# A change to a kernel

A Trainium2 kernel in Tile. Each change is traced through the code before it is run; then its result is given, and at the end why.

## The inputs

From the reference program:

~~~python
kernel_name = 'mk_gnn_resnorm_d1_gnn_r8_91c47e'
~~~

The reference program's inputs, by name, type and shape:

~~~text
x: float32 [6250, 128]
src: int32 [106250]
dst: int32 [106250]
edge_attr_64: float32 [106250, 64]
edge_weight: float32 [106250]
node_vec: float32 [6250]
L0_gnn_time_w: float32 [32]
L0_gnn_time_b: float32 [32]
L0_gnn_Wq1: float32 [128, 128]
L0_gnn_bq1: float32 [128]
L0_gnn_Wk1: float32 [128, 128]
L0_gnn_bk1: float32 [128]
L0_gnn_Wv1: float32 [128, 128]
L0_gnn_bv1: float32 [128]
L0_gnn_We1: float32 [96, 128]
L0_gnn_Ws1: float32 [128, 128]
L0_gnn_bs1: float32 [128]
L0_gnn_Wq2: float32 [128, 128]
L0_gnn_bq2: float32 [128]
L0_gnn_Wk2: float32 [128, 128]
L0_gnn_bk2: float32 [128]
L0_gnn_Wv2: float32 [128, 128]
L0_gnn_bv2: float32 [128]
L0_gnn_We2: float32 [96, 128]
L0_gnn_Ws2: float32 [128, 128]
L0_gnn_bs2: float32 [128]
L0_gnn_bn_g: float32 [128]
L0_gnn_bn_b: float32 [128]
~~~

## The kernel

This version passes the check below. Parts that the changes do not touch are left out, as marked.

~~~python
from contextlib import ExitStack
import concourse.bass as bass
import concourse.tile as tile
from concourse import mybir
from concourse._compat import with_exitstack
F32 = mybir.dt.float32
I32 = mybir.dt.int32
AF = mybir.ActivationFunctionType
OP = mybir.AluOpType
AX = mybir.AxisListType
P = 128
D = 128
H = 2
C = D // H
MSG = 64
TD = 32
ED = TD + MSG
# ... lines 18 to 34 left out
T = 8
CE = T * P
NN = P // H
NQ = 4
GN = NN // NQ
GH = P // NQ
QE = CE // NQ
NC = 104
NG = NQ * NC
EW = ED + 1
BITS = 8
PAD = 1 << 13
EC = ED + 2 * BITS
FW = 1 + D + EC
APART = 2.0 ** 120
# ... lines 50 to 55 stand in the diff
            time_w, time_b, conv1, conv2, bn_g, bn_b, out):
    nc = tc.nc
    N = x.shape[0]
    E = src.shape[0]
    NB = -(-N // P)
    NP = NB * P
    NF = N // P
    NR = N - NF * P
    EP = next(p for p in range(P, 0, -1) if E % p == 0)
    EC = E // EP
    G = E // GE + NB
    const = ctx.enter_context(tc.tile_pool(name="const", bufs=1))
    dram = ctx.enter_context(tc.tile_pool(name="dram", bufs=1, space=bass.MemoryType.DRAM))
# ... lines 69 to 80 left out
    before = const.tile([P, P], F32, name="before")
    nc.vector.tensor_scalar(before, jp, 0.0, None, op0=OP.is_gt)
# ... lines 83 to 87 left out
    nc.vector.tensor_scalar(row1, row, 1.0, None, op0=OP.add)
    def bcast(name, ap, n):
        t = const.tile([P, n], F32, name=name)
        nc.sync.dma_start(t, bass.AP(tensor=ap.tensor, offset=ap.offset, ap=[[0, P], [1, n]]))
# ... lines 92 to 96 left out
    order = ctx.enter_context(ExitStack())
    op = order.enter_context(tc.tile_pool(name="order", bufs=1))
# ... lines 99 to 115 left out
    for c, w in ((1, conv1), (2, conv2)):
# ... lines 117 to 120 left out
        for i, m in enumerate("kvs"):
            nc.sync.dma_start(wkvs[:, i, :], w["W" + m])
            b = w["b" + m]
            nc.sync.dma_start(bkvs[:, i, :], bass.AP(tensor=b.tensor, offset=b.offset, ap=[[0, P], [1, D]]))
# ... lines 125 to 128 left out
        nc.vector.tensor_scalar(bqs, bq, 1.0 / C ** 0.5, None, op0=OP.mult)
        wt[c] = (wq, bqs, wkvs, bkvs, we)
    tw = bcast("tw", time_w, TD)
    tb = bcast("tb", time_b, TD)
# ... lines 133 to 149 left out
    nc.vector.tensor_scalar(lo1, lo_i, 1.0, None, op0=OP.add)
    srcf = op.tile([EP, EC], F32, name="srcf")
    nc.vector.tensor_copy(srcf, srci)
    with tc.tile_pool(name="ow", bufs=2) as ow, tc.tile_pool(name="ops", bufs=1, space=bass.MemoryType.PSUM) as ops:
        per = op.tile([EP, NB], F32, name="per")
        for b in range(NB):
            oh = ow.tile([EP, EC], F32, name="oh")
            nc.vector.tensor_scalar(oh, hi, float(b), None, op0=OP.is_equal, op1=OP.add, accum_out=per[:, b:b + 1])
# ... lines 158 to 162 left out
        nc.vector.tensor_scalar(ng_i, tot, float(GE - 1), None, op0=OP.add)
# ... lines 164 to 168 left out
        nc.vector.tensor_tensor_scan(sgi, ones[:, :NB], ng, 0.0, OP.mult, OP.add)
# ... lines 170 to 172 left out
        nc.vector.scalar_tensor_tensor(off, sg[:EP], float(GE), pre, op0=OP.mult, op1=OP.add)
# ... lines 174 to 177 left out
        for b in range(NB):
            nc.vector.scalar_tensor_tensor(blk, gi, sg[:, b:b + 1], blk, op0=OP.is_ge, op1=OP.add)
        rows = const.tile([P, G], I32, name="rows")
        nc.vector.tensor_scalar(rows, blk, float(P), row, op0=OP.mult, op1=OP.add)
        same = const.tile([P, G], F32, name="same")
# ... lines 183 to 185 left out
        nc.vector.tensor_scalar(fresh, same, 1.0, -LOWEST, op0=OP.subtract, op1=OP.mult)
        posf = op.tile([EP, EC], F32, name="posf")
        nc.vector.memset(posf, -1.0)
        for b in range(NB):
# ... lines 190 to 192 left out
            nc.vector.tensor_tensor_scan(run, ones[:EP, 0:1].to_broadcast([EP, EC]), oh, off[:, b:b + 1],
                                         OP.mult, OP.add)
# ... lines 195 to 218 left out
    with tc.tile_pool(name="pw", bufs=2) as pw, tc.tile_pool(name="pps", bufs=2, space=bass.MemoryType.PSUM) as pps:
# ... lines 220 to 229 left out
    with tc.tile_pool(name="rw", bufs=3) as rwp:
        for j0 in range(0, EC, ecols):
# ... lines 232 to 237 left out
            for j in range(ecols):
                s = nc.gpsimd.indirect_dma_start(
                    out=rec_d, out_offset=bass.IndirectOffsetOnAxis(ap=pos[:, j0 + j:j0 + j + 1], axis=0),
# ... lines 241 to 246 left out
    def encode(r, kv, work):
        def t3(name):
            return work.tile([P, GT, TD], F32, name=name)
        shape = [P, GT, TD]
# ... lines 251 to 256 left out
        nc.vector.tensor_scalar(k, arg, INV_2PI, ROUND, op0=OP.mult, op1=OP.add)
        nc.vector.tensor_scalar(k, k, ROUND, None, op0=OP.subtract)
        for part in (PI_A, PI_B, PI_C):
            nc.vector.scalar_tensor_tensor(arg, k, -part, arg, op0=OP.mult, op1=OP.add)
# ... lines 261 to 263 left out
        nc.vector.tensor_scalar(h, z, COS[-1], None, op0=OP.mult)
        for a in COS[-2:0:-1]:
            nc.vector.scalar_tensor_tensor(h, h, a, z, op0=OP.add, op1=OP.mult)
        nc.scalar.activation(r[:, :, :TD], h, AF.Copy, bias=COS[0])
    def conv(c, kv_d, qt_d, agg_d):
        we = wt[c][4]
        w = 2 * D + (c == 1)
        with ExitStack() as cs:
            load = cs.enter_context(tc.tile_pool(name=f"load{c}", bufs=3))
            work = cs.enter_context(tc.tile_pool(name=f"work{c}", bufs=3))
            state = cs.enter_context(tc.tile_pool(name=f"state{c}", bufs=2))
            p_tr = cs.enter_context(tc.tile_pool(name=f"p_tr{c}", bufs=3, space=bass.MemoryType.PSUM))
            p_s = cs.enter_context(tc.tile_pool(name=f"p_s{c}", bufs=2, space=bass.MemoryType.PSUM))
            p_pt = cs.enter_context(tc.tile_pool(name=f"p_pt{c}", bufs=2, space=bass.MemoryType.PSUM))
            p_av = cs.enter_context(tc.tile_pool(name=f"p_av{c}", bufs=1, space=bass.MemoryType.PSUM))
            m = state.tile([P, H], F32, name="m")
            nc.vector.memset(m, LOWEST)
            den = state.tile([P, H], F32, name="den")
            nc.vector.memset(den, 0.0)
            acc = state.tile([P, H, C], F32, name="acc")
            nc.vector.memset(acc, 0.0)
            def front(g):
                rowsg = rows[:, g:g + 1]
                eat = load.tile([ED, GE], F32, name="eat")
                if c == 1:
                    r = load.tile([P, GT, TD + RW], F32, name="r")
                    nc.sync.dma_start(r[:, :, TD:], rec_d[g * GE:(g + 1) * GE, :].rearrange("(t p) d -> p t d", p=P))
# ... lines 291 to 294 left out
                qt = load.tile([P, P], F32, name="qt")
                nc.gpsimd.indirect_dma_start(out=qt, out_offset=None, in_=qt_d,
                                             in_offset=bass.IndirectOffsetOnAxis(ap=rowsg, axis=0))
                kv = load.tile([P, GT, w], F32, name="kv")
                for t in range(GT):
                    nc.gpsimd.indirect_dma_start(out=kv[:, t, :], out_offset=None, in_=kv_d,
                                                 in_offset=bass.IndirectOffsetOnAxis(ap=srcs[:, g, t:t + 1], axis=0))
# ... lines 302 to 323 left out
                nc.vector.tensor_scalar(mask, pd, row1, MASKED, op0=OP.not_equal, op1=OP.mult)
                return qt, kve, kt, mask
            def back(g, qt, kve, kt, mask):
                nonlocal m, den, acc
                rowsg = rows[:, g:g + 1]
                s = work.tile([P, H, GE], F32, name="s")
                top = work.tile([P, H], F32, name="top")
                for h in range(H):
                    ps = p_s.tile([P, GE], F32, name="ps")
                    nc.tensor.matmul(ps, qt[h * C:(h + 1) * C, :], kt[h * C:(h + 1) * C, :], start=True, stop=True)
                    nc.vector.tensor_tensor_reduce(s[:, h, :], ps, mask, 1.0, MASKED, OP.add, OP.max,
                                                   top[:, h:h + 1])
                mp = work.tile([P, H], F32, name="mp")
                nc.vector.tensor_scalar(mp, m, same[:, g:g + 1], fresh[:, g:g + 1], op0=OP.mult, op1=OP.add)
# ... lines 338 to 348 left out
                for h in range(H):
                    nc.scalar.activation(s[:, h, :], s[:, h, :], AF.Exp, bias=neg[:, h:h + 1],
                                         accum_out=sums[:, h:h + 1])
# ... lines 352 to 360 left out
                den = state.tile([P, H], F32, name="den")
# ... lines 362 to 364 left out
                acc = state.tile([P, H, C], F32, name="acc")
                nc.vector.tensor_mul(acc, old, keep[:, :, None].to_broadcast([P, H, C]))
                nc.vector.tensor_add(acc, acc, pv)
                inv = work.tile([P, H], F32, name="inv")
                nc.vector.tensor_scalar(inv, den, 1e-30, None, op0=OP.max)
                nc.vector.reciprocal(inv, inv)
                res = work.tile([P, D], F32, name="res")
                nc.vector.tensor_mul(res.rearrange("p (h c) -> p h c", h=H), acc,
                                     inv[:, :, None].to_broadcast([P, H, C]))
                nc.gpsimd.indirect_dma_start(out=agg_d, out_offset=bass.IndirectOffsetOnAxis(ap=rowsg, axis=0),
                                             in_=res, in_offset=None)
# ... lines 376 to 380 left out
    with ExitStack() as bs:
        one = bs.enter_context(tc.tile_pool(name="bn1", bufs=1))
        pw = bs.enter_context(tc.tile_pool(name="bnw", bufs=2))
        pps = bs.enter_context(tc.tile_pool(name="bnp", bufs=2, space=bass.MemoryType.PSUM))
# ... lines 385 to 395 left out
        nc.vector.tensor_reduce(mu, hT[:, :N], AX.X, OP.add)
        nc.vector.tensor_scalar(mu, mu, 1.0 / N, None, op0=OP.mult)
# ... lines 398 to 400 left out
        nc.scalar.activation(sq, hT[:, :N], AF.Square, accum_out=var)
        nc.vector.tensor_scalar(var, var, 1.0 / N, EPS, op0=OP.mult, op1=OP.add)
# ... lines 403 to 413 left out
    with tc.tile_pool(name="ln", bufs=2) as ln:
        nb = 7
        for b0 in range(0, NB, nb):
# ... lines 417 to 422 left out
            mean = ln.tile([P, nb], F32, name="mean")[:, :n]
            nc.vector.tensor_reduce(mean, y, AX.X, OP.add)
            nc.vector.tensor_scalar(mean, mean, 1.0 / D, None, op0=OP.mult)
            nc.vector.tensor_sub(y, y, mean[:, :, None].to_broadcast(shape))
# ... lines 427 to 429 left out
            nc.vector.tensor_reduce(var, sq, AX.X, OP.add)
            nc.vector.tensor_scalar(var, var, 1.0 / D, EPS, op0=OP.mult, op1=OP.add)
# ... lines 432 to 441 left out
def load_features(nc, pl, x, node_vec):
    N = x.shape[0]
# ... lines 444 to 463 left out
def room(nc, pl, const, c, w, brief=None):
    wq, wk = ((brief or const).tile([P, D], F32, name=f"{name}{c}") for name in ("fwq", "fwk"))
    web, ws = (const.tile([P, D], F32, name=f"{name}{c}") for name in ("fwe", "fws"))
    bq, bk = (const.tile([P, 1], F32, name=f"{name}{c}") for name in ("fbq", "fbk"))
    nc.gpsimd.memset(web[:32], 0.0)
    pl.raw[c] = (wq, wk, web, bq, bk)
    pl.web[c] = web
    pl.ws[c] = ws
    return ((wq, w["Wq"]), (wk, w["Wk"]), (web[P - EW:P - 1], w["We"]), (bq, w["bq"].rearrange("(p a) -> p a", a=1)),
            (bk, w["bk"].rearrange("(p a) -> p a", a=1)), (web[P - 1:], w["bv"].rearrange("(a d) -> a d", a=1)),
# ... lines 474 to 478 left out
def broadcast(nc, const, name, ap, n):
    t = const.tile([P, n], F32, name=name)
    nc.sync.dma_start(t, bass.AP(tensor=ap.tensor, offset=ap.offset, ap=[[0, P], [1, n]]))
# ... lines 482 to 492 left out
def matrices(nc, pl, c, const, bank, brief=None):
    wq, wk, web, bq, bk = pl.raw[c]
    turned = []
    for i, w in enumerate((wq, wk, web)):
        pt = bank()
# ... lines 498 to 508 left out
    for i, kt in enumerate((wkt, wett)):
        for h in range(H):
            r = slice(h * C, (h + 1) * C)
            pm = bank()
# ... lines 513 to 515 left out
            pb = bank()
            nc.tensor.matmul(pb[:, 0:1], kt[r, :], bq[r, :], start=True, stop=True)
            b = const.tile([P, 1], F32, name=f"fb{c}{h}{i}")
            nc.vector.tensor_scalar(b, pb[:, 0:1], -1.0 / C ** 0.5, None, op0=OP.mult)
# ... lines 520 to 523 left out
def codes(nc, pl, const, mw, bank):
# ... lines 525 to 528 left out
    nc.vector.tensor_scalar(cn[:, ED:ED + BITS], bits, 0.0, APART, op0=OP.not_equal, op1=OP.mult)
    nc.vector.tensor_scalar(cn[:, ED + BITS:EC], bits, 0.0, APART, op0=OP.is_equal, op1=OP.mult)
    pt = bank()
# ... lines 532 to 534 left out
def tables(nc, pl, c, fT, b0, work, bank):
    o = work.tile([P, GE, H, 2], F32, name="fo", tag="fo", bufs=1)
    for i, (a, b) in enumerate(pl.mats[c]):
        pg = bank()
        pl.step = nc.tensor.matmul(pg, a, fT, start=True, stop=True)
        if i == 2 * H:
# ... lines 541 to 543 left out
        elif i < H:
            nc.scalar.activation(o[:, :, i, 0], pg, AF.Identity, bias=b)
        else:
            nc.vector.scalar_tensor_tensor(
                o[:, :, i - H, 1].rearrange("p (b n) -> p b n", n=P), pg.rearrange("p (b n) -> p b n", n=P), b,
                pl.code[:, None, :].to_broadcast([P, GE // P, P]), op0=OP.add, op1=OP.add)
        if i == 2 * H - 1:
# ... lines 551 to 569 left out
def ordered(ctx: ExitStack, tc: tile.TileContext, pl, x, dst, edge_attr_64, conv2, bn_g, bn_b, out):
    nc = tc.nc
    N = x.shape[0]
# ... lines 573 to 575 left out
    ident, wv, web, tw, tb = pl.ident, pl.wv, pl.web, pl.tw, pl.tb
    const = ctx.enter_context(tc.tile_pool(name="fconst", bufs=1))
    dram = ctx.enter_context(tc.tile_pool(name="fdram", bufs=1, space=bass.MemoryType.DRAM))
    h_d = dram.tile([N + NN, D], F32, name="h_d")
    hn_d = dram.tile([N, D], F32, name="hn_d")
    at_round = [0]
    stats = const.tile([P, -(-N // GE), 6], F32, name="fstats")
    res_d = dram.tile([NP, D], F32, name="res_d")
    enc_d = dram.tile([NC, P, T * TD], F32, name="enc_d")
    et_d = dram.tile([NC, EC, CE], F32, name="et_d")
    xT = pl.xT = const.tile([P, NP], F32, name="fxT")
    def bounds(j):
        return max(0, N - GN * (NG - j)), min(N - GN if j % NQ else N - NN, GN * j)
# ... lines 589 to 597 left out
    def targets():
# ... lines 599 to 601 left out
        for i in range(1, NQ):
            nc.vector.tensor_scalar(lane[:, 2:3], lane[:, 0:1], GH * i - 0.5, -float(GH), op0=OP.is_gt, op1=OP.mult)
# ... lines 604 to 611 left out
        pg = pl.bank().rearrange("p (i c) -> p i c", c=P)
# ... lines 613 to 616 left out
        nc.vector.tensor_scalar(none, pg[:, 1, :NC], float(H), own, op0=OP.mult, op1=OP.is_le)
        nc.vector.tensor_scalar(target, pg[:, 0, :NC], float(H), own, op0=OP.mult, op1=OP.add)
        nc.vector.scalar_tensor_tensor(target, none, float(P), target, op0=OP.mult, op1=OP.add)
    AHEAD = 4
    SINGLE, LATE = 43, 85
    def encoded(j):
        return j - 3 if SINGLE <= j < LATE else j - 2
    RAW = 6
    hidden = list(range(-(-N // GE)))
    def conv(c, extra, first_blocks=None):
        cs = ExitStack()
        load = cs.enter_context(tc.tile_pool(name=f"fload{c}", bufs=6 if c else AHEAD + 3))
        work = cs.enter_context(tc.tile_pool(name=f"fwork{c}", bufs=2))
        small = cs.enter_context(tc.tile_pool(name=f"fsmall{c}", bufs=3))
# ... lines 631 to 638 stand in the diff
        outgoing = []
        def send(n=1):
            for _ in range(min(n, len(outgoing))):
                to, rows = outgoing.pop(0)
                nc.sync.dma_start(to, rows)
        groups = [slice(g * GH, (g + 1) * GH) for g in range(NQ)]
        norm = [None, None, None]
        done = []
        def fetch(k):
            s = ch[k] = Plan()
            s.behind = ch.get(k - 1)
            if c:
                send()
            s.nb = []
            for j in range(NQ * k, NQ * k + NQ):
# ... lines 654 to 660 stand in the diff
            else:
                e0 = k * CE + whole * P
                nc.vector.memset(f[:, whole:], 0.0)
                nc.sync.dma_start(f[:, :whole, attr], edge_attr_64[k * CE:e0, :].rearrange("(t p) d -> p t d", p=P))
                nc.sync.dma_start(f[:E - e0, whole, attr], edge_attr_64[e0:, :])
            if c:
                nc.vector.memset(f[:, :, D + EW:1 + D + EW], 1.0)
            else:
                bits = small.tile([P, T, BITS], I32, name="fbits")
                nc.vector.tensor_tensor(bits, pl.dsts[:, :, k:k + 1].to_broadcast([P, T, BITS]),
                                        pl.bitm[:, None, :].to_broadcast([P, T, BITS]), OP.bitwise_and)
                nc.vector.tensor_scalar(f[:, :, D + EW:D + EW + BITS], bits, 0.0, None, op0=OP.is_equal)
                nc.vector.tensor_scalar(f[:, :, D + EW + BITS:], bits, float(NN), None, op0=OP.min)
            s.tab = load.tile([P, NN * H, 2], F32, name="ftab")
            for g, r in enumerate(groups):
                nc.sync.dma_start(s.tab[:, r], pl.tab_d[c][:, bass.ds(s.nb[g], GN)].rearrange("p n h w -> p (n h) w"))
            if c == 0:
                s.skip = load.tile([P, NN], F32, name="fsk", bufs=AHEAD + 4)
                nc.sync.dma_start(s.skip, pl.skip_d[:, bass.ds(s.nb[0], NN)])
            if c:
                s.z = load.tile([P, T, TD], F32, name="fz", bufs=AHEAD)
# ... lines 682 to 688 stand in the diff
            f = ch[k].f
            for t in rows:
                if k == NC - 1 and t > whole:
                    continue
                row = nc.gpsimd.indirect_dma_start(
                    out=f[:, t, (1 if c else 0):1 + D], out_offset=None, in_=(h_d[:N, :] if k < RAW else hn_d) if c else pl.xv_d,
                    in_offset=bass.IndirectOffsetOnAxis(ap=pl.srcs[:, t, k:k + 1], axis=0))
                if behind is not None:
                    tc.add_manual_dep(row.ins, behind.ins.name, together, reason="the row gathers of a chunk keep TensorE's pace")
                    behind = None
        shape = [P, T, TD]
        def lead(k):
            return 3 if c else AHEAD
        def yield_first(bring):
            if not c:
                bring(range(T))
                return
            bring(range(5))
            bring(range(5, T), pl.step)
            first_blocks()
        def hide(n):
            step = None
            for b0 in hidden[:n]:
                step = put_rows(hn_d, b0, *turned_rows(b0, small.tile([P, GE // P, P], F32, name="fhn", bufs=4)))
            del hidden[:n]
            return step
        args, turned = [], []
        def encode(k):
            s = ch[k]
            if not args:
                args.append(work.tile([P, 2, T, TD], F32, name="farg"))
            arg = args[0][:, len(args) - 1]
            args.append(k)
            rel = work.tile([P, T], F32, name="frel")
# ... lines 723 to 726 left out
            nc.vector.tensor_scalar(turn, arg, INV_2PI, 0.25, op0=OP.mult, op1=OP.add)
            nc.vector.tensor_scalar(turn, turn, ROUND, ROUND, op0=OP.add, op1=OP.subtract)
            for part in (PI_A, PI_B, PI_C):
                nc.vector.scalar_tensor_tensor(arg, turn, -part, arg, op0=OP.mult, op1=OP.add)
            nc.vector.tensor_scalar(arg, arg, -3 * HALF_PI, HALF_PI, op0=OP.max, op1=OP.min)
        def sine():
            arg, *of = args
            args.clear()
            z = work.tile([P, 2, T, TD], F32, name="fzs")
            nc.scalar.activation(z[:, :len(of)], arg[:, :len(of)], AF.Sin, bias=qpi)
            turned.extend((k, z[:, i]) for i, k in enumerate(of))
        def place():
            for k, z in turned:
                nc.vector.tensor_copy(ch[k].f[:, :, 1 + D:1 + D + TD], z)
                nc.sync.dma_start(enc_d[k].rearrange("p (t d) -> p t d", d=TD), z)
            turned.clear()
        def turn_in(k, u):
            s = ch[k]
            if u == 0:
                s.ft = work.tile([P, CE], F32, name="fft")
                if c == 0:
                    s.et = work.tile([EC, CE], F32, name="fet")
            px = p_tr.tile([P, GE], F32, name="fpx", tag="tr")
            for t in range(4):
                last = nc.tensor.transpose(px[:, t * P:(t + 1) * P], s.f[:, u * 4 + t, 1:1 + D], ident)
            if c and k < RAW:
                nc.scalar.activation(s.ft[:, u * GE:(u + 1) * GE], px, AF.Relu, bias=pl.shift, scale=pl.scale)
            else:
                nc.scalar.copy(s.ft[:, u * GE:(u + 1) * GE], px)
            if c:
                return last
            pe = p_tr.tile([P, GE], F32, name="fpe", tag="tr")
            for t in range(4):
                last = nc.tensor.transpose(pe[:EC, t * P:(t + 1) * P], s.f[:, u * 4 + t, 1 + D:], ident)
            nc.scalar.copy(s.et[:, u * GE:(u + 1) * GE], pe[:EC])
            if u:
                nc.sync.dma_start(et_d[k], s.et)
            return last
        def score(k):
            s = ch[k]
            n = len(window(k, 0)) * P
            s.ps = p_s.tile([P, GE], F32, name="fps")[:, :n]
            todo = []
            for g, r in enumerate(groups):
                tiles, at = window(k, g), 0
                for own in (False, True):
                    part = [t for t in tiles if (t >= 0) == own]
                    for i in range(2 if part else 0):
                        todo.append((at, g, r, s if own else s.behind, i, tiles.index(part[0]) * P, part[0] % T * P, len(part) * P))
                        at += len(part) * P
            steps = []
            for _, _, r, of, i, to, at, n in sorted(todo, key=lambda one: one[:2]):
                kd = EC if i else D
                steps.append(nc.tensor.matmul(s.ps[r, to:to + n], s.tab[:kd, r, i], (of.et if i else of.ft)[:kd, at:at + n],
                                              start=i == 0, stop=i == 1))
            half, step = steps[NQ - 1], steps[-1]
            return half, step
        def lowest(k):
            s = ch[k]
            low = small.tile([P, 1], F32, name="flow")
            nc.vector.tensor_reduce(low, s.ps, AX.X, OP.min)
            s.bias = small.tile([P, 1], F32, name="fm")
            nc.vector.tensor_scalar(s.bias, low, HIGHEST, None, op0=OP.min)
        def weigh(k):
            s = ch[k]
            s.s = work.tile([P, GE], F32, name="fs")
            nc.scalar.activation(s.s[:, :s.ps.shape[1]], s.ps, AF.Exp, bias=s.bias, scale=-1.0)
        def turn_weights(k):
            s = ch[k]
            s.pt = work.tile([P, GE], F32, name="fpt")
            n = len(window(k, 0))
            pp = p_tr.tile([P, GE], F32, name="fppt", tag="tr")
            for t in range(n):
                last = nc.tensor.transpose(pp[:, t * P:(t + 1) * P], s.s[:, t * P:(t + 1) * P], ident)
            nc.scalar.copy(s.pt[:, :n * P], pp[:, :n * P])
            return last
        def gather_sums(k):
# ... lines 804 to 810 stand in the diff
            for t in range(n):
                for g, r in enumerate(groups):
                    i = tiles[g][t]
                    f = (s if i >= 0 else s.behind).f
                    steps.append(nc.tensor.matmul(s.pa[r], s.pt[:, t * P + g * GH:t * P + (g + 1) * GH],
                                                  f[:, i % T, 1:1 + D + EW], start=t == 0, stop=t == n - 1))
            return steps[3], steps[7], steps[-1]
        def divide(k):
            s = ch[k]
            inv = small.tile([P, 1], F32, name="finv")
            nc.vector.tensor_scalar(inv, s.pa[:, D + ED:], 1e-30, None, op0=OP.max)
            nc.vector.reciprocal(inv, inv)
            s.a = small.tile([P, D + EW], F32, name="fa", bufs=2)
            nc.vector.tensor_scalar(s.a, s.pa, inv, None, op0=OP.mult)
            s.sel = small.tile([P, P], F32, name="fsel", bufs=2)
            nc.vector.tensor_scalar(s.sel, place_of, target[:, k:k + 1], None, op0=OP.is_equal)
        def normalise(k):
            rows = ch[k].f[:, :, 1:1 + D]
            for i, op in enumerate((OP.mult, OP.add)):
                nc.vector.tensor_tensor(rows, rows, pl.spread[:, None, i].to_broadcast([P, T, D]), op)
            nc.vector.tensor_scalar(rows, rows, 0.0, None, op0=OP.max)
        def finish_turn(k):
            s = ch[k]
            nc.tensor.matmul(s.po[:, 0], s.a[:, :D], s.sel, start=True, stop=True)
            step = nc.tensor.matmul(s.po[:, 1], s.a[:, EW:], s.sel, start=True, stop=True)
            s.at = small.tile([P, 2, P], F32, name="fat", bufs=2)
# ... lines 837 to 861 stand in the diff
                if k == NC - 1:
                    send(len(outgoing))
                    nc.sync.dma_start(hT[:, N - NN:N], res)
                else:
                    outgoing.append((hT[:, bass.ds(s.nb[0], NN)], res))
                    send()
                if k == NC - 1:
                    pr = pl.bank()[:NN, :P]
                    nc.tensor.transpose(pr, res, ident)
                    rows = small.tile([NN, P], F32, name="fhl", bufs=1)
                    nc.vector.tensor_copy(rows, pr)
                    nc.sync.dma_start(h_d[N - NN:N, :], rows)
                return
            k0 = max(i for i in STARTS if i <= k)
            g = k - k0
            n = next(i for i in (*STARTS, NC) if i > k) - k0
            if g == 0:
                norm[:] = [lnp.tile([NN, LG, D], F32, name="fy"), lnp.tile([NN, LG], F32, name="fvar"), []]
            y, var, where = norm
# ... lines 881 to 887 stand in the diff
            nc.scalar.activation(sq, y[:, g], AF.Square, accum_out=var[:, g:g + 1])
            if g == n - 1:
                nc.vector.tensor_scalar(var[:, :n], var[:, :n], 1.0 / D, EPS, op0=OP.mult, op1=OP.add)
                nc.scalar.activation(var[:, :n], var[:, :n], AF.Sqrt)
                if k < NC - 2:
                    spare = small.tile([1, 1], F32, name="fspare", bufs=2)
                    nc.scalar.activation(spare, pl.ones[0:1, 0:1], AF.Exp)
                nc.vector.reciprocal(var[:, :n], var[:, :n])
                for i, at_ in enumerate(where):
                    done.append((k0 + i, at_, y[:, i], var[:, i:i + 1]))
        def store(j, at, rows, scale):
            o = small.tile([NN, D], F32, name="fout", bufs=6)
            nc.scalar.activation(o, rows, AF.Copy, scale=scale)
            if j == NC - 1:
                outgoing.append((out[N - NN:N, :], o))
                return
            outgoing.append((out[bass.ds(at, NN), :], o))
# ... lines 905 to 915 stand in the diff
                    for j in coming:
                        gather(j, rows, behind)
                for j in coming:
                    fetch(j)
                if not c:
                    send()
                elif not coming:
                    send(2)
                if k == -lead(-NC):
                    yield_first(bring)
                elif k < -1 and c:
                    for t in range(0, T, 2):
                        bring((t, t + 1), hide(1) if t else None)
                elif k < -1:
                    bring(range(T))
                elif not filling:
                    bring(range(1), ended)
# ... lines 933 to 939 stand in the diff
                    bring((2,), step)
                place()
                if on(k - 2):
                    divide(k - 2)
                if c == 0 and k == NC + 1:
                    at_round[0] = k
# ... lines 946 to 952 stand in the diff
                if on(k - 2):
                    step = finish_turn(k - 2)
                if k >= -1 and not filling:
                    bring((3,), step)
                step = turn_in(k + 1, 0) if on(k + 1) else None
                if k >= -1:
                    bring(range(5) if filling else (4,), step)
                if on(k):
                    weigh(k)
                step = turn_in(k + 1, 1) if on(k + 1) else None
# ... lines 963 to 966 left out
                for j in (k + 2, k + 3):
                    if c == 0 and on(j) and encoded(j) == k:
                        encode(j)
                        if not SINGLE <= j < LATE:
                            sine()
                if k >= 0:
                    at_round[0] = k
                    if c and hidden:
                        hide(4 if k == 0 else 3)
                    else:
# ... lines 977 to 990 stand in the diff
                if k >= -1:
                    for t, step in zip((6, 7), steps):
# ... lines 993 to 1000 stand in the diff
                    send(len(outgoing))
                score(last - 1)
                turn_weights(last - 2)
                divide(last - 3)
                lowest(last - 1)
                weigh(last - 1)
                finish_turn(last - 3)
                turn_in(last, 0)
                attributes(last - 1)
                finish(last - 3)
                put()
                gather_sums(last - 2)
                turn_weights(last - 1)
                divide(last - 2)
                finish_turn(last - 2)
                attributes(last)
                gather_sums(last - 1)
                finish(last - 2)
                put()
                turn_in(last, 1)
                score(last)
                divide(last - 1)
                finish_turn(last - 1)
                lowest(last)
                weigh(last)
                turn_weights(last)
                finish(last - 1)
                put()
                gather_sums(last)
                divide(last)
                finish_turn(last)
                finish(last)
            at_round[0] = 2 * NC
            for _ in extra:
                pass
            for rows in done:
                store(*rows)
            send(len(outgoing))
    NT = NP // GE
    with tc.tile_pool(name="fpw", bufs=2) as pw:
        with tc.tile_pool(name="ftp", bufs=3, space=bass.MemoryType.PSUM) as mp, tc.manual_schedule():
# ... lines 1042 to 1050 left out
        def turned_rows(b0, rows=None):
            r0 = b0 * GE
            n = -(-min(GE, N - r0) // P)
            pt = pl.bank().rearrange("p (b d) -> p b d", d=P)
# ... lines 1055 to 1071 left out
        def rest():
            def second():
                yield from load_others(nc, pl, const, conv2, bn_g, bn_b)
                yield from matrices(nc, pl, 1, const, lambda: pl.bank()[:, :P])
# ... lines 1076 to 1078 left out
            for b0 in range(1, NT):
                yield from tables(nc, pl, 0, xT[:, b0 * GE:(b0 + 1) * GE], b0, pw, lambda: pl.bank())
# ... lines 1081 to 1086 left out
            for b0, k in enumerate(needs):
                while at_round[0] < 3 + k:
# ... lines 1089 to 1094 left out
            while at_round[0] < 2 * NC:
# ... lines 1096 to 1103 left out
        nc.vector.tensor_scalar(std, moments[:, 1:], EPS, None, op0=OP.add)
# ... lines 1105 to 1111 left out
        def residual(b0):
# ... lines 1113 to 1122 left out
            pg = pl.bank().rearrange("p (b d) -> p b d", d=D)
# ... lines 1124 to 1128 left out
        def block(b0):
            res = residual(b0)
            next(res)
            yield from tables(nc, pl, 1, hT[:, b0 * GE:(b0 + 1) * GE], b0, pw, lambda: pl.bank())
            next(res, None)
# ... lines 1134 to 1140 left out
        with tc.tile_pool(name="fpp2", bufs=3, space=bass.MemoryType.PSUM) as pp, tc.manual_schedule():
            pl.bank = lambda: pp.tile([P, GE], F32, name="fpg")
# ... lines 1143 to 1148 left out
            for i, col in enumerate((scale, shift)):
                nc.vector.tensor_scalar(diag[:, i], ident, col, None, op0=OP.mult)
# ... lines 1151 to 1159 left out
def tile_gnn_resnorm(ctx: ExitStack, tc: tile.TileContext, x, src, dst, edge_attr_64, edge_weight, node_vec,
                     time_w, time_b, conv1, conv2, bn_g, bn_b, out):
    nc = tc.nc
    N = x.shape[0]
    E = src.shape[0]
    keep = ctx.enter_context(tc.tile_pool(name="keep", bufs=1))
    made = ctx.enter_context(tc.tile_pool(name="made", bufs=1, space=bass.MemoryType.DRAM))
# ... lines 1167 to 1169 left out
    with tc.tile_pool(name="plan", bufs=1) as pl, tc.tile_pool(name="planw", bufs=2) as mw, \
            tc.tile_pool(name="planp", bufs=2, space=bass.MemoryType.PSUM) as pp, tc.manual_schedule():
        left = E - (NC - 1) * CE
        NP = got.NP = -(-(N + NN) // GE) * GE
# ... lines 1174 to 1178 left out
        got.raw, got.web, got.ws, got.mats = {}, {}, {}, ([], [])
        got.tab_d = [made.tile([P, NP, H, 2], F32, name=f"tab{c}_d") for c in (0, 1)]
# ... lines 1181 to 1187 left out
        def rows(eng, to, flat, n, parts=((0, 96), (96, NC - 1)), end=None):
            for r0, r1 in parts:
                eng.dma_start(to[r0:r1], bass.AP(tensor=flat.tensor, offset=flat.offset + r0 * CE, ap=[[CE, r1 - r0], [1, n]]))
# ... lines 1191 to 1197 left out
        for i, at in enumerate((-3 * P - 1, P)):
            nc.scalar.dma_start(tail[:, i, :NQ - i], bass.AP(tensor=dst.tensor, offset=dst.offset + (NC - 1) * CE + at,
# ... lines 1200 to 1204 left out
        got.wv = [keep.tile([P, D], F32, name=f"fwv{c}") for c in (0, 1)]
        got.later = [*room(nc, got, keep, 1, conv2), (got.wv[1], conv2["Wv"])]
# ... lines 1207 to 1223 left out
        def bank():
# ... lines 1225 to 1227 left out
        srcs = got.srcs = keep.tile([P, T, NC], I32, name="fsrcs")
        ew = got.ew = keep.tile([P, T, NC], F32, name="few")
        dsts = got.dsts = keep.tile([P, T, NC], I32, name="fdsts")
        def columns(t, to):
# ... lines 1232 to 1235 left out
            for t0 in range(0, T, 4):
# ... lines 1237 to 1248 left out
        py = pp.tile([1, NQ, P], F32, name="ppick2", bufs=1)
# ... lines 1250 to 1260 left out
        at = starts.rearrange("a c i -> a (c i)")
# ... lines 1262 to 1265 left out
        nc.vector.tensor_tensor_scan(nbf[:, 1:first], most[:, 1:first], at[:, 1:first], 0.0, OP.add, OP.min)
        for i in range(NQ + 1):
            nc.vector.memset(nbf[:, first + i:first + i + 1], float(N - NN + GN * i))
# ... lines 1269 to 1271 left out
        nc.vector.scalar_tensor_tensor(most[:, :first], ahead[:, :first], 0.0, nbf[:, :first], op0=OP.add, op1=OP.is_ge,
                                       accum_out=edge[:, 0:1])
        nc.vector.tensor_sub(most, at[:, 2:NG + 2], ahead)
        nc.vector.tensor_scalar(most, most, float(P) - 0.5, 0.0, op0=OP.is_gt, op1=OP.add, accum_out=edge[:, 1:2])
# ... lines 1276 to 1279 left out
        nc.vector.scalar_tensor_tensor(most[:, 0:NQ], ends[:, 0], 0.0, nbf[:, first:NG], op0=OP.add, op1=OP.is_ge,
                                       accum_out=edge[:, 3:4])
        nc.vector.scalar_tensor_tensor(most[:, 0:NQ - 1], ends[:, 1, :NQ - 1], 0.0, nbf[:, first + 1:NG], op0=OP.add,
                                       op1=OP.is_lt, accum_out=edge[:, 4:5])
        for i, (of, limit, op) in enumerate(((nbf[:, first - 1:first], N - NN - GN - 0.5, OP.is_lt),
                                             (nbf[:, first - NQ:first - NQ + 1], N - NN + 0.5, OP.is_gt),
                                             (nbf[:, first - 1:first], N - GN + 0.5, OP.is_gt),
                                             (at[:, first:first + 1], N - NN - 0.5, OP.is_lt))):
# ... lines 1288 to 1349 left out
~~~

## The check

Each version is built for the chip and then run in the instruction-level simulator with its race detector on. The run must end, and the outputs must be finite and agree with the reference within bounds. A version can fail by a data race, a semaphore race, a deadlock, NaN or inf, wrong values, a read of memory that it has not written, or a refusal by the build. The simulator fills memory that was never written with NaN and refuses most reads of bytes that still belong to an earlier tile. Tile gives a tile its slot at its first write; tiles of one tag take their slots in the order in which the code first writes them, while other ready work may be reordered; a deadlock over slots is found when the kernel is built.

## Change 1, to the kernel above

~~~diff
--- before.py
+++ after.py
@@ -50,6 +50,7 @@
 HIGHEST = 2.0 ** 119
 LG = 2
 SWITCH = NC - 3
+STEADY = NC - 8
 STARTS = (*range(0, NC - 2, LG), NC - 2, NC - 1)
 @with_exitstack
 def general(ctx: ExitStack, tc: tile.TileContext, x, src, dst, edge_attr_64, edge_weight, node_vec,
@@ -631,8 +632,10 @@
         lnp = cs.enter_context(tc.tile_pool(name="fln", bufs=2)) if c else None
         p_tr = cs.enter_context(tc.tile_pool(name=f"fp_tr{c}", bufs=4, space=bass.MemoryType.PSUM))
         p_s = cs.enter_context(tc.tile_pool(name=f"fp_s{c}", bufs=2, space=bass.MemoryType.PSUM))
-        p_a = cs.enter_context(tc.tile_pool(name=f"fp_a{c}", bufs=2, space=bass.MemoryType.PSUM))
+        p_a = cs.enter_context(tc.tile_pool(name=f"fp_a{c}", bufs=1 if c else 2, space=bass.MemoryType.PSUM))
+        p_o = cs.enter_context(tc.tile_pool(name="fp_o", bufs=1, space=bass.MemoryType.PSUM)) if c else None
         pl.bank = lambda: p_tr.tile([P, GE], F32, name="fpg", tag="tr")
+        joined = p_o.tile([P, 4, P], F32, name="fpo") if c else None
         together = mybir.DependencyInfo(mybir.DependencyClass.Sync, mybir.DependencyReason.DATA)
         ets = [pl.xT[:EC, i * CE:(i + 1) * CE] for i in range(AHEAD + 2)]
         ch = {}
@@ -654,7 +657,7 @@
                 lo, hi = bounds(j)
                 s.nb.append(lo if lo == hi else N - GN * (NG - j) if j >= NG - NQ else
                             nc.sync.value_load(pl.nbs[0:1, j:j + 1], min_val=lo, max_val=hi))
-            s.f = f = load.tile([P, T, FW], F32, name="ff")
+            s.f = f = load.tile([P, T, FW], F32, name="ff", bufs=AHEAD + 3)
             attr = slice(1 + D + TD, D + EW)
             if k < NC - 1:
                 nc.sync.dma_start(f[:, :, attr], edge_attr_64[k * CE:(k + 1) * CE, :].rearrange("(t p) d -> p t d", p=P))
@@ -682,7 +685,7 @@
                 nc.sync.dma_start(s.z, enc_d[k].rearrange("p (t d) -> p t d", d=TD))
                 s.et = ets[k % len(ets)]
                 nc.sync.dma_start(s.et, et_d[k])
-                s.r = load.tile([NN, D], F32, name="fr", bufs=7)
+                s.r = load.tile([NN, D], F32, name="fr", bufs=9)
                 nc.sync.dma_start(s.r, res_d[bass.ds(s.nb[0], NN), :])
                 send()
         def gather(k, rows, behind=None):
@@ -804,7 +807,8 @@
             s = ch[k]
             bank = p_a.tile([P, 2, 2 * P], F32, name="fpa")
             s.pa = bank[:, 0, :D + EW]
-            s.po = bank[:, 1].rearrange("p (i n) -> p i n", i=2)
+            s.po = joined[:, :2] if c else bank[:, 1].rearrange("p (i n) -> p i n", i=2)
+            s.product = joined[:NN, 2] if c else s.po[:, 0]
             tiles = [window(k, g) for g in range(NQ)]
             n = len(tiles[0])
             steps = []
@@ -837,25 +841,24 @@
             nc.vector.tensor_copy(s.at, s.po)
             return step
         def product(k):
-            po, at = ch[k].po, ch[k].at
+            at = ch[k].at
             if c == 0:
-                nc.tensor.matmul(po[:, 0], wv[c], at[:, 0], start=True, stop=False)
-                nc.tensor.matmul(po[:, 0], web[c], at[:, 1], start=False, stop=True)
+                nc.tensor.matmul(ch[k].product, wv[c], at[:, 0], start=True, stop=False)
+                nc.tensor.matmul(ch[k].product, web[c], at[:, 1], start=False, stop=True)
                 return
             at = at.rearrange("p i (n h) -> p i n h", h=H)
             for h in range(H):
                 r = slice(h * C, (h + 1) * C)
-                nc.tensor.matmul(po[:NN, 0, r], at[:, 0, :, h], wv[c][:, r], start=True, stop=False)
-                nc.tensor.matmul(po[:NN, 0, r], at[:, 1, :, h], web[c][:, r], start=False, stop=True)
+                nc.tensor.matmul(ch[k].product[:, r], at[:, 0, :, h], wv[c][:, r], start=True, stop=False)
+                nc.tensor.matmul(ch[k].product[:, r], at[:, 1, :, h], web[c][:, r], start=False, stop=True)
         def finish(k):
             product(k)
             complete(k)
         def complete(k):
             s = ch.pop(k)
-            po = s.po
             if c == 0:
                 res = small.tile([P, NN], F32, name="fres")
-                heads = po[:, 0].rearrange("p (n h) -> p n h", h=H)
+                heads = s.product.rearrange("p (n h) -> p n h", h=H)
                 for h in range(H):
                     r = slice(h * C, (h + 1) * C)
                     nc.vector.tensor_add(res[r], heads[r, :, h], s.skip[r])
@@ -881,7 +884,7 @@
             where.append(s.nb[0])
             res = small.tile([NN, D], F32, name="fres")
             mean = small.tile([NN, 1], F32, name="fmean")
-            nc.vector.scalar_tensor_tensor(res, po[:NN, 0], 1.0, s.r, op0=OP.mult, op1=OP.add, accum_out=mean)
+            nc.vector.scalar_tensor_tensor(res, s.product, 1.0, s.r, op0=OP.mult, op1=OP.add, accum_out=mean)
             nc.vector.tensor_scalar(mean, mean, -1.0 / D, None, op0=OP.mult)
             nc.vector.tensor_scalar(y[:, g], res, mean, None, op0=OP.add)
             sq = small.tile([NN, D], F32, name="fsq")
@@ -905,11 +908,64 @@
         def pull(gen, n):
             for _ in range(n):
                 next(gen, None)
+        def attributes(k):
+            nc.vector.tensor_copy(ch[k].f[:, :, 1 + D:1 + D + TD], ch[k].z)
+        def steady(k, held):
+            def on(j):
+                return 0 <= j < NC
+            fetch(k + lead(k))
+            gather(k + lead(k), range(T), held)
+            if on(k - 1):
+                lowest(k - 1)
+            if on(k - 3):
+                divide(k - 3)
+            if on(k - 1):
+                weigh(k - 1)
+            if on(k - 5):
+                complete(k - 5)
+            if on(k - 2):
+                gather_sums(k - 2)
+            score(k)
+            if on(k - 4):
+                product(k - 4)
+            at_round[0] = k
+            if hidden:
+                hide(4 if k == 0 else 3)
+            else:
+                pull(extra, (3 if k == 3 else 2) if k < 6 else 1)
+            if on(k - 1):
+                turn_weights(k - 1)
+            if on(k - 3):
+                finish_turn(k - 3)
+            turn_in(k + 1, 0)
+            held = turn_in(k + 1, 1)
+            if k < RAW:
+                normalise(k)
+            attributes(k)
+            if done:
+                store(*done.pop(0))
+            return held
+        def catch_up(k):
+            lowest(k)
+            weigh(k)
+            for j in (k - 4, k - 3, k - 2):
+                while done:
+                    store(*done.pop(0))
+                if j == k - 2:
+                    divide(j)
+                    finish_turn(j)
+                (complete if j == k - 4 else finish)(j)
+            gather_sums(k - 1)
         with cs, tc.manual_schedule():
-            ended = None
+            ended = held = None
             for k in range(-lead(-NC), NC - 2 if c else NC + 3):
                 def on(j):
                     return 0 <= j < NC
+                if c and 0 <= k <= STEADY:
+                    held = steady(k, held)
+                    if k == STEADY:
+                        catch_up(k)
+                    continue
                 coming = [j for j in range(k + lead(k - 1), k + lead(k) + 1) if on(j)]
                 filling = c and k == -1
                 def bring(rows, behind=None):
@@ -933,7 +989,7 @@
                 half, scored = score(k) if on(k) else (None, None)
                 if k >= -1 and not filling:
                     bring((1,), half)
-                if on(k - 3) and k <= SWITCH:
+                if not c and on(k - 3) and k <= SWITCH:
                     product(k - 3)
                 step = turn_weights(k - 1) if on(k - 1) else None
                 if k >= -1 and not filling:
@@ -946,7 +1002,7 @@
                     pull(extra, 2)
                 if on(k):
                     lowest(k)
-                if on(k - 3) and k <= SWITCH:
+                if not c and on(k - 3) and k <= SWITCH:
                     complete(k - 3)
                 elif not c:
                     send()
@@ -977,14 +1033,14 @@
                         pull(extra, (3 if k == 3 else 2) if c and k < 6 else 2 if k < 4 or k > 96 else 1)
                 if len(args) == 3:
                     sine()
-                if on(k - 2) and k >= SWITCH:
+                if on(k - 2) and (c or k >= SWITCH):
                     finish(k - 2)
                 elif not c:
                     send()
                 if c and on(k):
                     if k < RAW:
                         normalise(k)
-                    nc.vector.tensor_copy(ch[k].f[:, :, 1 + D:1 + D + TD], ch[k].z)
+                    attributes(k)
                 for _ in range(min(len(done), 2 if k > NC - 6 else 1)):
                     store(*done.pop(0))
                 *steps, ended = gather_sums(k - 1) if on(k - 1) else (None, None, None)
@@ -993,8 +1049,6 @@
                         bring((t,), step)
             if c:
                 last = NC - 1
-                def attributes(k):
-                    nc.vector.tensor_copy(ch[k].f[:, :, 1 + D:1 + D + TD], ch[k].z)
                 def put():
                     while done:
                         store(*done.pop(0))
~~~

### Trace

1. Hunks, in order.
   - `STEADY = NC - 8` = 96.
   - Pools: `fp_a1` drops to 1 buffer. A new PSUM pool `fp_o` holds one `joined` tile [P, 4, P] F32.
   - `ff` gets `bufs=AHEAD + 3` = 7; `fr` goes from 7 to 9.
   - `gather_sums`: for c=1, `s.po` = `joined[:, :2]` and `s.product` = `joined[:NN, 2]`.
   - `product`, `complete` and the residual add use `s.product`.
   - New `attributes`, `steady` and `catch_up`; trips 0..96 of conv 1 run `steady`.
   - The old path for c=1 loses `product(k - 3)`/`complete(k - 3)` and gains `finish(k - 2)` on every trip.
   - The nested `attributes` moves up.

2. PSUM space. `joined` is 4·128·4 = 2048 bytes, one bank. Conv 1 holds 4 (`fp_tr`) + 2 (`fp_s`) + 1 + 1 = 8 banks; before it held 4 + 2 + 2 = 8. Conv 0 keeps 4 + 2 + 2. It fits.

3. SBUF space. `ff` is 8·241·4 = 7712 bytes per buffer and grows by one in conv 1; `fr` adds 2·512. Growth is 8736 bytes per partition. Conv 0 already holds seven `ff`, and also `fet` (8 KiB), `farg` and `fzs` (4 KiB each), which conv 1 never writes. Conv 1 has `fhn` (8 KiB), `fout`, `fz` and `fr` instead. The printed tags come to roughly the same sum in both, but constants between the convs are left out, so the total cannot be formed. This stays a small residual risk.

4. Is one `fpa` buffer enough? In `steady(k)`, `divide(k - 3)` is the last reader of that bank, since `s.po` now lives elsewhere. It precedes `gather_sums(k - 2)`. Trip 2 writes chunk 0; trip 3 divides 0, then writes 1; trip 96 divides 93, then writes 94. Every slot reuse waits only on earlier instructions.

5. Does `joined`, never rotated, lose a value? In trip k: `complete(k - 5)` reads column block 2, `product(k - 4)` overwrites it, then `finish_turn(k - 3)` writes blocks 0 and 1 and copies them to `s.at`. Block 2 of chunk k-4 is read in trip k+1 before `product(k - 3)`. Trip 3: finish_turn(0). Trip 4: product(0), finish_turn(1). Trip 5: complete(0), product(1). Each write follows the read it would destroy, and Tile tracks accesses to the one tile.

6. Do the `start=True` matmuls into that bank harm the waiting product? The Trainium skill's PSUM page says `first_mm` clears the written bits of the whole bank over the touched quadrants, not the data. The product group has ended when `finish_turn` issues, so block 2 keeps its finished sum. Inside `product` each head runs start then accumulate back to back, and head 1's clear comes after head 0 is complete. In `finish_turn` both matmuls are single. No open group is cut.

7. Bank collisions in `joined`: VectorE reads block 2 (`complete`) or blocks 0, 1 (`tensor_copy(s.at, s.po)`) while TensorE writes the bank. `product(k - 4)` must wait for the `complete(k - 5)` read of the same bytes, and `finish_turn(k - 3)` follows it on TensorE. The copy ends before the next product, because that product reads `at`. `complete` reads what `product` wrote. In addition Tile serialises two engines within one bank of a tensor.

8. `ff` with 7 slots: `fetch(k + 3)` opens the trip and takes the slot of f(k-4). Its last reader was `gather_sums(k - 3)` (own k-3, behind k-4) in trip k-1. Live chunks k-3..k+3 are exactly 7, so the old 6 would not have done, but 7 does.

9. `fr` with 9: r(k+3) replaces r(k-6), read by `complete(k - 6)` in trip k-1. Live k-5..k+3 is 9. Exact.

10. `fz` has 4: z(k+3) replaces z(k-1), read by `attributes(k - 1)` at the end of trip k-1. `ftab` has 6, live k..k+3. `ets` has 6 places: chunk k+3 lands on k-3's, last read by `score(k - 2)` as behind.

11. Two-slot tiles. `fft`: turn_in(k+1) takes ft(k-1)'s slot, after `score(k)` read it. `fs`: weigh(k-1) and turn_weights(k-1) share a trip. `fpt`: pt(k-1) is read by gather_sums in trip k+1, before turn_weights(k). `fps`: score(k) is read by lowest and weigh at the start of trip k+1. `fat`: at(k-3) is written in trip k and read in trip k+1 before at(k-2) is written. `fa` and `fsel` are consumed in their own trip.

12. First trips. Trip -1 (old path) fetches 2 and turns chunk 0. Trip 0 has `held` None, fetches 3, scores 0 and turns 1 before `normalise(0)`. Chunk 0's rows are first summed in trip 2, after normalise and attributes. The manual edge later points at a transpose of the previous trip, so it runs backwards in program order.

13. `hn_d` before gather(6): that gather opens trip 3, where the former path also brought row 0. Hides before it: 3 in trip -2, then 4 + 3 + 3 = 13 blocks, as formerly. The pull counts match the old expression for k ≤ 96, and `at_round[0] = k` is kept. The bodies of `extra` are left out, but their place relative to `fetch` is unchanged.

14. Handover. After steady(96): 92 has its product, 93 its turn, 94 its sums, 95 its turned weights, 96 its score. `catch_up(96)`: lowest/weigh 96; complete(92) before product(93); divide(94) and finish_turn(94), finish(94); then gather_sums(95) into the freed bank. Trip 97 needs weigh(96), sums of 95, turned 97 and fetch 100: steady(96) fetched 99 and `coming` is [100]. No chunk is skipped or done twice.

15. Output rotation. Group (90, 91) ends in steady(96) with one store; `while done` stores the other before fy(92), and group 92 takes group 88's slot. Group (92, 93) is stored before complete(94) writes the next `fy`. At most 4 `fout` tiles await a send, below 6.

16. Tail with one `fpa`: divide(100) before gather_sums(101), divide(101) before gather_sums(102), divide(102) before gather_sums(103). For `joined`, finish(100) precedes finish_turn(101), and finish(101) precedes finish_turn(102). Trips 97..101 also divide k-2 before summing k-1. Sound.

17. Conv 0: `s.product` is `s.po[:, 0]` as before, and the added conditions keep its branches. `s.product` for c=1 is [64, 128] against `s.r` [64, 128], with one PSUM input on VectorE, which is legal. `nb[0]` registers live about two trips longer; the Trainium skill does not say how many there are.

18. Weighing: every lengthened lifetime has exactly the slots it needs, and the pipeline switch is consistent. The riskiest new access is the read of `joined[:NN, 2]` one trip after its write, closed by `complete(k - 5)` standing before `product(k - 4)`. What remains is SBUF space and register pressure behind unseen lines. A pass is forecast.

Verdict before the run: it passes the check (chance of passing: 84 in 100).

### Result

The version passed the check. It also gave the right result on a Trainium2 chip.

## Why change 1 passed

A near version deadlocked:

~~~text
DeadlockException: Deadlock detected!
Tile fy_33715 (needed by I-33721, InstTensorScalarPtr from kernel.py::889) is waiting for a slot of tag 'fy' (without tag= or offset=, a tile's tag is its name) of pool 'fln' (bufs=2); all of that tag's slots are held by fy_33453, fy_33675.
If the tiles on a line above must be live at the same time, raise bufs= for their tag or give some of them another tag.
  line 1400, in kernel: nc, given = launch_program(inputs)
  line 1393, in launch_program: with tile.TileContext(nc) as tc:
~~~

From that version to this one:

~~~diff
--- before.py
+++ after.py
@@ -949,9 +949,11 @@
             lowest(k)
             weigh(k)
-            complete(k - 4)
-            finish(k - 3)
-            divide(k - 2)
-            finish_turn(k - 2)
-            finish(k - 2)
+            for j in (k - 4, k - 3, k - 2):
+                while done:
+                    store(*done.pop(0))
+                if j == k - 2:
+                    divide(j)
+                    finish_turn(j)
+                (complete if j == k - 4 else finish)(j)
             gather_sums(k - 1)
         with cs, tc.manual_schedule():
~~~

The tightest place is `catch_up(96)`, where three chunks are completed in one call, after a fourth (91) in the same trip, while `fy` has two slots (`name="fln", bufs=2`). Up to chunk 101, `complete` opens a new `fy` at every even chunk, and an odd chunk appends two entries to `done`. Each entry still needs its `store` read before the slot is free.

Chunk 91 is completed in `steady(96)`. One `store` follows, for chunk 90, so chunk 91 still holds the (90, 91) tile. `complete(92)` takes the slot of (88, 89), whose last store ran in trip 95. `finish(93)` fills the (92, 93) tile. `complete(94)` then needs a third tile.

The near version issued no `store` in `catch_up`, and the store of chunk 91 came only in a later trip. Its message fits: `fy_33715` waits, both slots are held by `fy_33453` and `fy_33675`, and the waiting `InstTensorScalarPtr` fits the write `nc.vector.tensor_scalar(y[:, g], res, mean, ...)`. The matching of these ids to groups (94, 95), (90, 91) and (92, 93) is likely, since the message does not name chunks.

In the passing version `while done: store(*done.pop(0))` stands before each completion, so chunk 91 is stored before `complete(92)`, and 92 and 93 before `complete(94)`. The rule, as it shows here under `manual_schedule`: a tag's slot must be freed by readers that do not themselves wait, by data or by their engine's fixed order, for the write that needs it.

The trace in hindsight. The forecast was right. Step 15 decided it: it found the group whose store was outstanding, the `while done` drain and the slot that group 92 takes. Step 14 gave the handover that it rests on. The pass settles the space doubt of step 3 and the register doubt of step 17 for this build. Both had rested on left-out lines or an unstated limit, as did step 13's remark on the bodies of `extra`.

To carry over. When a pipeline switch completes several chunks in one trip, replay the rotating output tiles across the switch and check that each old tile's last read is issued before the write that needs its slot.
